# A change to a kernel

A Trainium2 kernel in Tile. Each change is traced through the code before it is run; then its result is given, and at the end why.

## The inputs

From the reference program:

~~~python
kernel_name = 'mk_prb_d1_jaxref_r8_d2275f'
_drawn_inputs = setup_inputs
def setup_inputs(seed: int=0):
    np.random.seed(seed)
    _w = jnp.asarray
    def _L0_attn_setup():
        import jax, jax.numpy as jnp
        import numpy as np
        B, S, E, H = (2, 256, 128, 8)
        DH = E // H
        F = DH // 2
        key = jax.random.key(seed)
        ks = jax.random.split(key, 7)
        sc = E ** (-0.5)
        return {'x': jax.random.normal(ks[0], (B, S, E), dtype=jnp.float32), 'Wq': jax.random.normal(ks[1], (E, E), dtype=jnp.float32) * sc, 'Wk': jax.random.normal(ks[2], (E, E), dtype=jnp.float32) * sc, 'Wv': jax.random.normal(ks[3], (E, E), dtype=jnp.float32) * sc, 'norm_w': jnp.ones((H, DH), dtype=jnp.float32), 'Wo': jax.random.normal(ks[4], (E, E), dtype=jnp.float32) * sc, 'bo': jnp.zeros((E,), dtype=jnp.float32), 'diff_weight': jnp.float32(0.2)}
    _L0_attn_in = _L0_attn_setup()
    def _L0_ffn_setup():
        import jax, jax.numpy as jnp
        import numpy as np
        D_MODEL, FF_DIM = (128, 256)
        N_SHARED, N_ROUTED, TOP_K = (1, 8, 2)
        BATCH, SEQ = (2, 256)
        key = jax.random.key(seed)
        ks = jax.random.split(key, 8)
        init = lambda k, shape: jax.random.normal(k, shape, jnp.float32) * 0.02
        x = jax.random.normal(ks[0], (BATCH, SEQ, D_MODEL), jnp.float32)
        Wg = init(ks[1], (D_MODEL, N_ROUTED))
        Ws1 = init(ks[2], (D_MODEL, FF_DIM))
        Ws3 = init(ks[3], (D_MODEL, FF_DIM))
        Ws2 = init(ks[4], (FF_DIM, D_MODEL))
        We1 = init(ks[5], (N_ROUTED, D_MODEL, FF_DIM))
        We3 = init(ks[6], (N_ROUTED, D_MODEL, FF_DIM))
        We2 = init(ks[7], (N_ROUTED, FF_DIM, D_MODEL))
        return {'x': x, 'Wg': Wg, 'Ws1': Ws1, 'Ws3': Ws3, 'Ws2': Ws2, 'We1': We1, 'We3': We3, 'We2': We2}
    _L0_ffn_in = _L0_ffn_setup()
    _d = {'L0_attn_x': _L0_attn_in['x'], 'L0_attn_Wq': _L0_attn_in['Wq'], 'L0_attn_Wk': _L0_attn_in['Wk'], 'L0_attn_Wv': _L0_attn_in['Wv'], 'L0_attn_norm_w': _L0_attn_in['norm_w'], 'L0_attn_Wo': _L0_attn_in['Wo'], 'L0_attn_bo': _L0_attn_in['bo'], 'L0_attn_diff_weight': _L0_attn_in['diff_weight'], 'L0_ffn_Wg': _L0_ffn_in['Wg'], 'L0_ffn_Ws1': _L0_ffn_in['Ws1'], 'L0_ffn_Ws3': _L0_ffn_in['Ws3'], 'L0_ffn_Ws2': _L0_ffn_in['Ws2'], 'L0_ffn_We1': _L0_ffn_in['We1'], 'L0_ffn_We3': _L0_ffn_in['We3'], 'L0_ffn_We2': _L0_ffn_in['We2']}
    _x0 = _d['L0_attn_x']
    _d['L0_attn_x'] = jax.random.normal(jax.random.fold_in(jax.random.key(seed), 1), (8, 512, 128), dtype=_x0.dtype)
    del _x0
    return _d
def setup_inputs(seed=0):
    import zlib
    import numpy as np
    out = dict(_drawn_inputs(seed))
    spreads = {'L0_attn_norm_w': (1.0, 0.2), 'L0_attn_bo': (0.0, 0.1)}
    factors = {'L0_ffn_Wg': 8.0,
     'L0_ffn_Ws1': 8.0,
     'L0_ffn_Ws3': 8.0,
     'L0_ffn_Ws2': 8.0,
     'L0_ffn_We1': 8.0,
     'L0_ffn_We3': 8.0,
     'L0_ffn_We2': 8.0}
    for name, (base, spread) in spreads.items():
        noise = np.random.default_rng([zlib.crc32(name.encode()), seed]).standard_normal(out[name].shape)
        drawn = base * np.exp(spread * noise) if base else spread * noise
        out[name] = jnp.asarray(drawn.astype(out[name].dtype))
    for name, factor in factors.items():
        out[name] = (out[name] * factor).astype(out[name].dtype)
    return out
~~~

## The kernel

This version passes the check below.

~~~python
from collections import deque
from contextlib import ExitStack
import concourse.bass as bass
import concourse.tile as tile
from concourse import mybir
from concourse.ap import dram_disjoint_views
from concourse.masks import make_identity, make_upper_triangular
from concourse._compat import with_exitstack
F32 = mybir.dt.float32
F32R = mybir.dt.float32r
I32 = mybir.dt.int32
AF = mybir.ActivationFunctionType
ALU = mybir.AluOpType
AX = mybir.AxisListType
PSUM = bass.MemoryType.PSUM
P = 128
H, DH, F = 8, 16, 8
LN_EPS = 1e-05
RMS_EPS = 1.1920928955078125e-07
TOP_K, N_SHARED = 2, 1
HH = 2 * H
STACK = 4 * F
SHIFT = STACK
WHOLE = 64
@with_exitstack
def kernel_body(
    ctx: ExitStack,
    tc: tile.TileContext,
    x: bass.AP,
    Wq: bass.AP,
    Wk: bass.AP,
    Wv: bass.AP,
    norm_w: bass.AP,
    Wo: bass.AP,
    bo: bass.AP,
    diff_weight: bass.AP,
    Wg: bass.AP,
    Ws1: bass.AP,
    Ws3: bass.AP,
    Ws2: bass.AP,
    We1: bass.AP,
    We3: bass.AP,
    We2: bass.AP,
    out: bass.AP,
):
    nc = tc.nc
    B, S, E = x.shape
    NT = S // P
    NE, _, FF = We1.shape
    NF = FF // P
    OUT_SCALE = 0.5 / (N_SHARED + TOP_K)
    TILES = B * NT
    BLOCKS = TOP_K * TILES + NE
    QUAD = 4
    QUADS = BLOCKS // QUAD
    assert BLOCKS % QUAD == 0
    const = ctx.enter_context(tc.tile_pool(name="const", bufs=1))
    p1 = ctx.enter_context(tc.tile_pool(name="p1", bufs=1))
    p2 = ctx.enter_context(tc.tile_pool(name="p2", bufs=2))
    p3 = ctx.enter_context(tc.tile_pool(name="p3", bufs=3))
    p4 = ctx.enter_context(tc.tile_pool(name="p4", bufs=4))
    p8 = ctx.enter_context(tc.tile_pool(name="p8", bufs=8))
    p9 = ctx.enter_context(tc.tile_pool(name="p9", bufs=9))
    ps_1 = ctx.enter_context(tc.tile_pool(name="ps_1", bufs=1, space=PSUM))
    ps_3 = ctx.enter_context(tc.tile_pool(name="ps_3", bufs=3, space=PSUM))
    dram = ctx.enter_context(tc.tile_pool(name="dram", bufs=1, space=bass.MemoryType.DRAM))
    def small_psum(name):
        return ps_3.tile([P, S], F32, tag="mm", name=name)
    def load_x(b, name, queue=nc.sync):
        xt = p9.tile([P, NT, E], F32, tag="x", name=f"{name}_{b}")
        queue.dma_start(out=xt, in_=x[b].rearrange("(p t) e -> p t e", t=NT))
        return xt
    xn = {0: load_x(0, "xn")}
    w_raw = const.tile([P, 4, E], F32, name="w_raw")
    for i, w in enumerate((Wq, Wk, Wv, Wo)):
        (nc.sync if i < 2 else nc.scalar).dma_start(out=w_raw[:, i, :], in_=w)
    for b in range(1, B):
        xn[b] = load_x(b, "xn", nc.scalar if b < 4 else nc.sync)
    ident = const.tile([P, P], F32, name="ident")
    make_identity(nc, ident)
    minus_half = const.tile([P, NT], F32, name="minus_half")
    nc.gpsimd.memset(minus_half, -0.5)
    zeros = const.tile([P, E], F32, name="zeros")
    nc.gpsimd.memset(zeros, 0.0)
    ones = const.tile([P, TILES * NE], F32, name="ones")
    wg = const.tile([P, NE], F32, name="wg")
    nc.sync.dma_start(out=wg, in_=Wg)
    LONG = H * S
    noughts = dram.tile([2, LONG], F32, name="noughts")
    dw = const.tile([P, 1], F32, name="dw")
    nw = const.tile([P, 1], F32, name="nw")
    bo_b = const.tile([P, E], F32, name="bo_b")
    s1 = const.tile([P, FF], F32, name="s1")
    s3 = const.tile([P, FF], F32, name="s3")
    s2 = const.tile([P, NF, E], F32, name="s2")
    def later_loads():
        nc.sync.dma_start(
            out=noughts.rearrange("a (p e) -> (a p) e", e=2 * LONG // P), in_=zeros[:, : 2 * LONG // P]
        )
        nc.sync.dma_start(out=dw, in_=diff_weight.partition_broadcast(P))
        nc.sync.dma_start(out=nw, in_=norm_w.rearrange("h (e o) -> (h e) o", o=1))
        nc.sync.dma_start(out=bo_b, in_=bo.partition_broadcast(P))
        nc.sync.dma_start(out=s1, in_=Ws1)
        nc.sync.dma_start(out=s3, in_=Ws3)
        nc.sync.dma_start(out=s2, in_=Ws2.rearrange("(c p) d -> p c d", p=P))
        nc.sync.dma_start(out=results[TOP_K * T + BLOCKS * P :, :], in_=zeros[0:1, :])
    WIDE = 2 * FF + NF * E
    experts = dram.tile([NE * P, WIDE], F32, name="experts")
    T = B * S
    tokens = dram.tile([T, E], F32, name="tokens")
    results = dram.tile([TOP_K * T + BLOCKS * P + 1, E], F32, name="results")
    rev = const.tile([P, NE], F32, name="rev")
    vals = []
    qst = []
    kst = []
    for i in range(2):
        vals.append(const.tile([P, NT, H, 32], F32, name=f"vals{i}"))
        qst.append(const.tile([P, H, S], F32R, name=f"qst{i}"))
        kst.append(const.tile([P, H, S], F32R, name=f"kst{i}"))
    nc.vector.memset(kst[0].bitcast(F32), 1.0)
    nc.gpsimd.memset(qst[0].bitcast(F32), 0.0)
    def later_constants():
        nc.gpsimd.memset(ones, 1.0)
        for e in range(NE):
            nc.gpsimd.memset(rev[:, e : e + 1], float(NE - e))
        for v in vals:
            nc.gpsimd.memset(v, 1.0)
    state = {b: {} for b in range(B)}
    gate = const.tile([P, TILES, NE], F32, name="gate")
    def norm(b):
        xt = xn[b]
        stats = p2.tile([P, NT, 6], F32, tag="stats", name=f"stats_{b}")
        both = p2.tile([P, NT, 2], F32, tag="both", name=f"both_{b}")
        for t in range(NT):
            nc.vector.bn_stats(stats[:, t, :], xt[:, t, :])
        for t in range(NT):
            nc.vector.bn_aggr(both[:, t, :], stats[:, t, :])
        rstd = p2.tile([P, NT], F32, tag="rstd", name=f"rstd_{b}")
        nc.vector.tensor_scalar(rstd, both[:, :, 1], LN_EPS, None, ALU.add)
        nc.gpsimd.tensor_tensor(rstd, rstd, minus_half, ALU.pow)
        yield
        for t in range(NT):
            nc.vector.tensor_scalar(
                xt[:, t, :], xt[:, t, :], both[:, t, 0:1], rstd[:, t : t + 1], ALU.subtract, ALU.mult
            )
        yield
    def keep_tokens(b):
        nc.sync.dma_start(
            out=tokens[b * S : (b + 1) * S, :].rearrange("(p t) e -> p t e", t=NT), in_=xn[b]
        )
    def turn(b):
        px = small_psum(f"px_{b}")
        for t in range(NT):
            nc.tensor.transpose(px[:, t * P : (t + 1) * P], xn[b][:, t, :], ident)
        xnT = p3.tile([P, S], F32, tag="xnT", name=f"xnT_{b}")
        return xnT, px
    pg = ps_1.tile([P, TILES * NE], F32, tag="av", name="pg")
    def gates(b, xnT):
        for t in range(NT):
            i = b * NT + t
            nc.tensor.matmul(
                pg[:, i * NE : (i + 1) * NE], xnT[:, t * P : (t + 1) * P], wg, start=True, stop=True
            )
    share = const.tile([P, TOP_K, TILES], F32, name="share")
    expert_of = const.tile([P, BLOCKS], I32, name="expert_of")
    tokens_at = const.tile([P, BLOCKS], mybir.dt.uint32, name="tokens_at")
    results_at = const.tile([P, BLOCKS], mybir.dt.uint32, name="results_at")
    def route():
        numbers, own, spare = (counted[n] for n in ("numbers", "own", "spare"))
        wide = [P, TILES, NE]
        def temp(name, shape=wide):
            return const.tile(shape, F32, name=name)
        place = const.tile([P, TOP_K, TILES], I32, name="place")
        pauses = 0
        def pause():
            nonlocal pauses
            if pauses % 2 == 0:
                yield 0, 0
            yield ("soon", "late")[pauses % 2]
            pauses += 1
        yield from pause()
        nc.vector.tensor_scalar(gate, gate, 1.0, None, ALU.add)
        for half in range(2):
            yield from pause()
            some = gate[:, half * TILES // 2 : (half + 1) * TILES // 2, :]
            nc.vector.reciprocal(some, some)
        rest, at = temp("rest"), temp("at")
        picked = temp("picked", [P, TOP_K, TILES, NE])
        first = temp("first", [P, TILES])
        left = gate
        for k in range(TOP_K):
            yield from pause()
            top = share[:, k, :]
            nc.vector.tensor_reduce(top, left, AX.X, ALU.max)
            nc.vector.tensor_tensor(at, left, top.unsqueeze(2).to_broadcast(wide), ALU.is_equal)
            yield from pause()
            nc.vector.tensor_tensor(at, at, rev.unsqueeze(1).to_broadcast(wide), ALU.mult)
            nc.vector.tensor_reduce(first, at, AX.X, ALU.max)
            nc.vector.tensor_tensor(
                picked[:, k], at, first.unsqueeze(2).to_broadcast(wide), ALU.is_equal
            )
            if k == 0:
                nc.vector.scalar_tensor_tensor(rest, picked[:, 0], -2.0, gate, ALU.mult, ALU.add)
                left = rest
        nc.vector.tensor_tensor(at, picked[:, 0], picked[:, 1], ALU.add)
        yield 0.9, 1
        flat = at.rearrange("p t e -> p (t e)")
        pc = small_psum("pc")
        n = TILES * NE
        nc.tensor.matmul(pc[:, :n], before, flat, start=True, stop=True)
        nc.tensor.matmul(pc[:, n : 2 * n], ones[:, :P], flat, start=True, stop=True)
        yield "soon"
        total = temp("total", [P, TILES])
        nc.vector.tensor_tensor(total, share[:, 0, :], share[:, 1, :], ALU.add)
        nc.vector.reciprocal(total, total)
        for k in range(TOP_K):
            nc.vector.scalar_tensor_tensor(
                share[:, k, :], share[:, k, :], OUT_SCALE, total, ALU.mult, ALU.mult
            )
        yield "late"
        pauses = 0
        counts = temp("counts", [P, NE, TILES])
        nc.vector.tensor_copy(
            counts, pc[:, n : 2 * n].rearrange("p (t e) -> p e t", e=NE)
        )
        ends = p2.tile([P, NE, TILES], F32, tag="h", name="ends")
        nc.vector.tensor_tensor_scan(
            ends.rearrange("p e t -> p (e t)"),
            ones,
            counts.rearrange("p e t -> p (e t)"),
            0.0,
            ALU.mult,
            ALU.add,
        )
        yield from pause()
        nc.vector.tensor_tensor(counts, ends, counts, ALU.subtract)
        begin = temp("begin", [P, NE])
        nc.vector.tensor_copy(begin, counts[:, :, 0])
        count = temp("count", [P, NE])
        nc.vector.tensor_tensor(count, ends[:, :, TILES - 1], begin, ALU.subtract)
        yield from pause()
        steps = temp("steps", [P, TILES])
        nc.vector.tensor_scalar(steps, numbers[:, :TILES], float(P), None, ALU.mult)
        full = rest.rearrange("p t e -> p (t e)").rearrange("p (e t) -> p e t", e=NE)
        nc.vector.tensor_tensor(
            full,
            count.unsqueeze(2).to_broadcast([P, NE, TILES]),
            steps.unsqueeze(1).to_broadcast([P, NE, TILES]),
            ALU.is_gt,
        )
        used = temp("used", [P, NE])
        nc.vector.tensor_reduce(used, full, AX.X, ALU.add)
        behind = temp("behind", [P, NE])
        nc.vector.tensor_tensor_scan(behind, ones[:, :NE], used, 0.0, ALU.mult, ALU.add)
        yield 0, 0
        yield "soon"
        past = p2.tile([P, BLOCKS, NE - 1], F32, tag="th", name="past")
        nc.vector.tensor_tensor(
            past,
            numbers[:, :BLOCKS].unsqueeze(2).to_broadcast([P, BLOCKS, NE - 1]),
            behind[:, : NE - 1].unsqueeze(1).to_broadcast([P, BLOCKS, NE - 1]),
            ALU.is_ge,
        )
        owner = temp("owner", [P, BLOCKS])
        nc.vector.tensor_reduce(owner, past, AX.X, ALU.add)
        nc.vector.tensor_copy(expert_of, owner)
        yield "late"
        nc.vector.tensor_tensor(behind, behind, used, ALU.subtract)
        nc.vector.scalar_tensor_tensor(behind, behind, float(P), begin, ALU.mult, ALU.subtract)
        nc.vector.tensor_tensor(
            counts, counts, behind.unsqueeze(2).to_broadcast([P, NE, TILES]), ALU.add
        )
        nc.vector.tensor_tensor(
            at,
            counts.rearrange("p e t -> p t e"),
            pc[:, :n].rearrange("p (t e) -> p t e", e=NE),
            ALU.add,
        )
        pauses = 0
        for k in range(TOP_K):
            yield from pause()
            nc.vector.tensor_tensor(picked[:, k], picked[:, k], at, ALU.mult)
            nc.vector.tensor_reduce(first, picked[:, k], AX.X, ALU.add)
            nc.vector.tensor_copy(place[:, k, :], first)
        yield from pause()
        part = const.tile([P, TOP_K, TILES], I32, name="part")
        nc.vector.tensor_scalar(part, place, 7, None, ALU.logical_shift_right)
        block = temp("block", [P, TOP_K, TILES])
        nc.vector.tensor_copy(block, part)
        nc.vector.tensor_scalar(part, place, P - 1, None, ALU.bitwise_and)
        inner = temp("inner", [P, TOP_K, TILES])
        nc.vector.tensor_copy(inner, part)
        pi = small_psum("pi")
        GROUP = 4
        groups = [(k, g) for k in range(TOP_K) for g in range(0, TILES, GROUP)]
        size = [P, GROUP, BLOCKS]
        begun = 0
        def count_in(here, what):
            nonlocal begun
            for t in range(GROUP):
                nc.tensor.matmul(
                    pi[:, :BLOCKS],
                    here[:, t, :],
                    what[:, t, :],
                    start=(begun == 0),
                    stop=(begun == TOP_K * TILES - 1),
                )
                begun += 1
        def ones_of(k, g):
            gs = slice(g, g + GROUP)
            here = p2.tile([P, GROUP, P], F32, tag="th", name=f"here_{k}_{g}")
            nc.vector.tensor_tensor(
                here,
                numbers[:, :P].unsqueeze(1).to_broadcast([P, GROUP, P]),
                inner[:, k, gs].unsqueeze(2).to_broadcast([P, GROUP, P]),
                ALU.is_equal,
            )
            yield
            what = p2.tile([P, GROUP, BLOCKS], F32, tag="h", name=f"what_{k}_{g}")
            for i, v in enumerate((block, own)):
                nc.vector.tensor_tensor(
                    what,
                    what if i else numbers[:, :BLOCKS].unsqueeze(1).to_broadcast(size),
                    v[:, k, gs].unsqueeze(2).to_broadcast(size),
                    (ALU.is_equal, ALU.mult)[i],
                )
            yield here, what
        def ones_aside(k, g):
            here, what = (p8.tile([P, WIDE], F32, tag="w", name=f"{n}_{k}_{g}") for n in ("here", "what"))
            here = here[:, : GROUP * P].rearrange("p (t s) -> p t s", s=P)
            what = what[:, : GROUP * BLOCKS].rearrange("p (t j) -> p t j", j=BLOCKS)
            for t in range(GROUP):
                at_t = slice(g + t, g + t + 1)
                nc.gpsimd.tensor_scalar(
                    here[:, t, :], numbers, inner[:, k, at_t], None, ALU.is_equal
                )
                nc.gpsimd.tensor_scalar(
                    what[:, t, :],
                    numbers[:, :BLOCKS],
                    block[:, k, at_t],
                    own[:, k, at_t],
                    ALU.is_equal,
                    ALU.mult,
                )
            return here, what
        aside = [ones_aside(*group) for group in groups[1::2][:2]]
        ahead = iter(groups[1::2][2:])
        for group in groups[::2]:
            yield 0, 0
            yield "soon"
            made = ones_of(*group)
            next(made)
            yield "late"
            here, what = next(made)
            yield 1.2, 0
            count_in(here, what)
            count_in(*aside.pop(0))
            yield "soon"
            later = next(ahead, None)
            if later:
                aside.append(ones_aside(*later))
        yield "late"
        mine = temp("mine", [P, BLOCKS])
        nc.vector.tensor_copy(mine, pi[:, :BLOCKS])
        other = temp("other", [P, BLOCKS])
        nc.vector.tensor_scalar(other, mine, float(T), float(-T), ALU.is_gt, ALU.mult)
        nc.vector.scalar_tensor_tensor(other, mine, -1.0, other, ALU.add, ALU.add)
        nc.vector.tensor_scalar(tokens_at, other, 0.0, None, ALU.max)
        nc.vector.tensor_scalar(other, mine, 0.5, None, ALU.is_lt)
        nc.vector.tensor_tensor(other, other, spare, ALU.mult)
        nc.vector.scalar_tensor_tensor(results_at, mine, -1.0, other, ALU.add, ALU.add)
        routed.append(True)
    blocks, done = {}, set()
    errands = deque()
    results_of = []
    routed = []
    stored = set()
    combined = []
    def prepare_dram():
        nc.gpsimd.dma_start(out=experts[:, 0:FF], in_=We1.rearrange("e p f -> (e p) f"))
        nc.gpsimd.dma_start(out=experts[:, FF : 2 * FF], in_=We3.rearrange("e p f -> (e p) f"))
        wide = experts.rearrange("(e p) f -> e p f", p=P)
        for c in range(NF):
            nc.gpsimd.dma_start(
                out=wide[:, :, 2 * FF + c * E : 2 * FF + (c + 1) * E],
                in_=We2[:, c * P : (c + 1) * P, :],
            )
    def fetch(q):
        xq = p2.tile([P, QUAD, E], F32, tag="xq", name=f"xq_{q}")
        ws = []
        blocks[q] = xq, ws
        def gather(n, w):
            j = q * QUAD + n
            nc.gpsimd.indirect_dma_start(
                out=xq[:, n, :],
                out_offset=None,
                in_=tokens[:, :],
                in_offset=bass.IndirectOffsetOnAxis(ap=tokens_at[:, j : j + 1], axis=0),
            )
            ws.append(w)
        for n in range(QUAD):
            yield 0, 0
            yield "late"
            w = p8.tile([P, WIDE], F32, tag="w", name=f"w_{q}_{n}")
            j = q * QUAD + n
            e = nc.values_load(
                expert_of[0:1, j : j + 1],
                engines=[mybir.EngineType.SP],
                min_val=0,
                max_val=NE - 1,
                skip_runtime_bounds_check_because="a count of NE - 1 comparisons",
            )
            nc.sync.dma_start(out=w, in_=experts[bass.ds(e * P, P), :])
            errands.append(lambda n=n, w=w: gather(n, w))
    def swiglu(products, tag, name):
        yield 1.75, 2
        ph, pl = products()
        yield "soon"
        th = p2.tile([P, S], F32, tag="th", name=f"th_{name}")
        nc.scalar.activation(th, ph, AF.Tanh, scale=0.5)
        nc.vector.scalar_tensor_tensor(th, th, 1.0, ph, ALU.add, ALU.mult)
        yield "late"
        h = p2.tile([P, S], F32, tag=tag, name=f"h_{name}")
        nc.vector.tensor_tensor(h, th, pl, ALU.mult)
        return h
    def expert(q):
        yield 0.45, 1
        xq, ws = blocks.pop(q)
        px = small_psum(f"pxq_{q}")
        for n in range(QUAD):
            nc.tensor.transpose(px[:, n * P : (n + 1) * P], xq[:, n, :], ident)
        yield "late"
        xT = p2.tile([P, S], F32, tag="xT", name=f"xT_{q}")
        nc.scalar.copy(xT, px)
        hs = []
        for c in range(NF):
            def products():
                pair = []
                for i in range(2):
                    ph = small_psum(f"ph_{q}_{c}_{i}")
                    for n in range(QUAD):
                        ns = slice(n * P, (n + 1) * P)
                        f = i * FF + c * P
                        nc.tensor.matmul(
                            ph[:, ns], ws[n][:, f : f + P], xT[:, ns], start=True, stop=True
                        )
                    pair.append(ph)
                return pair
            hs.append((yield from swiglu(products, "h", f"{q}_{c}")))
        yield 1.8, 1
        py = small_psum(f"py_{q}")
        for n in range(QUAD):
            ns = slice(n * P, (n + 1) * P)
            for c in range(NF):
                f = 2 * FF + c * E
                nc.tensor.matmul(
                    py[:, ns], hs[c][:, ns], ws[n][:, f : f + E], start=(c == 0), stop=(c == NF - 1)
                )
        yield "late"
        y = p2.tile([P, QUAD, E], F32, tag="y", name=f"y_{q}")
        nc.scalar.copy(y.rearrange("p n e -> p (n e)"), py)
        if not results_of:
            results_of.extend(dram_disjoint_views(results[:, :], BLOCKS))
        def scatter(n):
            j = q * QUAD + n
            nc.gpsimd.indirect_dma_start(
                out=results_of[j],
                out_offset=bass.IndirectOffsetOnAxis(ap=results_at[:, j : j + 1], axis=0),
                in_=y[:, n, :],
                in_offset=None,
            )
            if n == QUAD - 1:
                stored.add(q)
        for n in range(QUAD):
            errands.append(lambda n=n: scatter(n))
        done.add(q)
    def settle(b):
        st = state[b]
        st["sums"] = st.get("sums", 0) + 1
        if st["sums"] == 2:
            nc.sync.dma_start(out=out[b].rearrange("(p t) e -> p t e", t=NT), in_=st["r"])
            del state[b]
    def residual(b):
        st = state[b]
        r = st["r"] = load_x(b, "r")
        yield 0, 0
        yield "late"
        nc.gpsimd.tensor_tensor(r, r, bo_b.unsqueeze(1).to_broadcast([P, NT, E]), ALU.add)
    def combine(b):
        ys = []
        yield 0, 0
        yield "soon"
        r = state[b]["r"]
        for k in range(TOP_K):
            at = k * T + b * S
            y = p2.tile([P, NT, E], F32, tag="xq" if k else "y", name=f"ym_{b}_{k}")
            nc.sync.dma_start(
                out=y, in_=results[at : at + S, :].rearrange("(p t) e -> p t e", t=NT)
            )
            ys.append(y)
        combined.append(b)
        yield "late"
        for k, y in enumerate(ys):
            for t in range(NT):
                i = b * NT + t
                nc.vector.scalar_tensor_tensor(
                    r[:, t, :], y[:, t, :], share[:, k, i : i + 1], r[:, t, :], ALU.mult, ALU.add
                )
        settle(b)
    def prepare(b):
        st = state[b]
        yield 0.45, 1
        xnT, px = turn(b)
        st["xnT"] = xnT
        yield "late"
        nc.scalar.copy(xnT, px)
        yield 1.75, 2
        pqs = [small_psum(f"pq_{b}_{i}") for i in range(2)]
        for i in range(2):
            nc.tensor.matmul(
                pqs[i], w_c[:, i].rearrange("p i f u -> p (i f u)"), xnT, start=True, stop=True
            )
        parts = []
        for i in range(2):
            yield ("soon", "late")[i]
            upper = p1.tile([P, S], F32R, tag=f"upper{i}", name=f"upper_{b}_{i}")
            nc.scalar.copy(upper, pqs[i])
            lower = p1.tile([P, S], F32R, tag=f"lower{i}", name=f"lower_{b}_{i}")
            nc.vector.tensor_tensor(lower, pqs[i], upper.bitcast(F32), ALU.subtract)
            parts.append((upper, lower))
        q, k = qst[b % 2], kst[b % 2]
        if b > 1:
            for half in range(2):
                nc.sync.dma_start(
                    out=q[64 * half + SHIFT : 64 * half + SHIFT + 2]
                    .bitcast(F32)
                    .rearrange("p u s -> p (u s)"),
                    in_=noughts,
                )
        for part, i in ((0, 0), (0, 1), (1, 0), (1, 1)):
            dst = (q, k)[i]
            for s in range(2):
                row_of = (2 * part + s, part + 2 * s)[i]
                for half in range(2):
                    queue = nc.scalar if b == 0 and (part, i) == (0, 1) else nc.sync
                    queue.dma_start(
                        out=dst[64 * half + row_of : 64 * half + STACK : 4].bitcast(F32),
                        in_=parts[i][part][64 * half : 64 * half + 64, :].bitcast(F32),
                    )
        yield 0.9, 1
        pv = small_psum(f"pv_{b}")
        for t in range(NT):
            nc.tensor.matmul(
                pv[:, t * P : (t + 1) * P],
                xnT[:, t * P : (t + 1) * P],
                w_t[:, 0, :],
                start=True,
                stop=True,
            )
        yield "late"
        nc.scalar.copy(
            vals[b % 2].rearrange("p t h e -> p (t h) e")[:, :, 0:DH],
            pv.rearrange("p (n e) -> p n e", e=DH),
        )
    ROWS = [slice(WHOLE * i, WHOLE * (i + 1)) for i in range(2)]
    def maxima(b, w):
        q, k = qst[b % 2], kst[b % 2]
        most = p2.tile([P, NT, 2, 2], F32, tag="most", name=f"most_{b}_{w}")
        for u in range(2):
            for t in range(NT):
                free = (b, w) == (0, 0) or (b, w, u) == (0, 1, 0)
                tag = "sc" if free and t % 2 else "mx"
                sc = ps_1.tile([P, 2, S], F32, tag=tag, name=f"mx_{b}_{w}_{u}_{t}")
                for i in range(2):
                    nc.tensor.matmul(
                        sc[:, i, :],
                        q[ROWS[i], 2 * w + u, t * P : (t + 1) * P],
                        k[ROWS[i], 2 * w + u, :],
                        start=True,
                        stop=True,
                    )
                nc.vector.tensor_reduce(most[:, t, u, :], sc, AX.X, ALU.max, negate=True)
                yield
        parts = p2.tile([P, 2, 2, 2, NT], F32, tag="parts", name=f"parts_{b}_{w}")
        for i in range(2):
            m = most[:, :, :, i].rearrange("p t u -> p u t")
            nc.vector.tensor_copy(parts[:, i, 0].bitcast(F32R), m)
            nc.vector.tensor_tensor(parts[:, i, 1], m, parts[:, i, 0], ALU.subtract)
        n = 2 * 2 * 2 * NT
        state[b]["parts", w] = parts.rearrange("p i l u t -> p (i l u t)"), n
    def shift(b, w):
        q = qst[b % 2]
        yield 0.25, 1
        parts, n = state[b].pop(("parts", w))
        pm = small_psum(f"pm_{b}_{w}")
        nc.tensor.transpose(pm[:n, :P], parts, ident)
        yield "late"
        rows = p2.tile([n, P], F32, tag="rows", name=f"rows_{b}_{w}")
        nc.scalar.copy(rows, pm[:n, :P])
        for i in range(2):
            nc.sync.dma_start(
                out=q[64 * i + SHIFT : 64 * i + SHIFT + 2, 2 * w : 2 * w + 2, :].bitcast(F32),
                in_=rows[n // 2 * i : n // 2 * (i + 1), :],
            )
    def scores(b, w, c, u):
        sc = ps_1.tile([P, 2, S], F32, tag="sc", name=f"sc_{b}_{w}_{c}_{u}")
        for i in range(2):
            nc.tensor.matmul(
                sc[:, i, :],
                kst[b % 2][ROWS[i], 2 * w + u, c * P : (c + 1) * P],
                qst[b % 2][ROWS[i], 2 * w + u, :],
                start=True,
                stop=True,
            )
        pe = p4.tile([P, 2, S], F32, tag="pe", name=f"pe_{b}_{w}_{c}_{u}")
        nc.scalar.activation(pe, sc, AF.Exp, scale=F**-0.5)
        return pe
    def weigh(b, w, c, pes):
        st = state[b]
        if c == 0:
            st["av"] = ps_1.tile([P, S], F32, tag="av", name=f"av_{b}_{w}")
        for u in range(2):
            for i in range(2):
                g = 2 * u + i
                nc.tensor.matmul(
                    st["av"][32 * g : 32 * g + 32, :],
                    vals[b % 2][:, c, 2 * w + u, :],
                    pes[u][:, i, :],
                    start=(c == 0),
                    stop=(c == NT - 1),
                )
        if c == NT - 1:
            ov = st["ov", w] = p2.tile([P, S], F32, tag="ov", name=f"ov_{b}_{w}")
            nc.scalar.activation(ov, st["av"], AF.Identity, scale=sides)
    def shared(b):
        st = state[b]
        hs = []
        for c in range(NF):
            def products():
                pair = []
                for i, w in enumerate((s1, s3)):
                    ph = small_psum(f"ps_{b}_{c}_{i}")
                    nc.tensor.matmul(
                        ph, w[:, c * P : (c + 1) * P], st["xnT"], start=True, stop=True
                    )
                    pair.append(ph)
                return pair
            hs.append((yield from swiglu(products, "hs", f"s_{b}_{c}")))
        st["h"] = hs
    def fold(b, w):
        st = state[b]
        yield 0.45, 1
        if w == 0:
            st["o"] = p2.tile([P, NT, H, DH], F32, tag="o", name=f"o_{b}")
        ov = st.pop(("ov", w))
        po = small_psum(f"po_{b}_{w}")
        for t in range(NT):
            nc.tensor.transpose(po[:, t * P : (t + 1) * P], ov[:, t * P : (t + 1) * P], ident)
        yield "late"
        pn = po.rearrange("p (n r) -> p n r", r=32)
        n = 4 * NT
        rec = p2.tile([P, n], F32, tag="rec", name=f"rec_{b}_{w}")
        nc.vector.reciprocal(rec, pn[:, :, DH])
        on = p2.tile([P, n, DH], F32, tag="on", name=f"on_{b}_{w}")
        nc.vector.tensor_tensor(
            on, pn[:, :, 0:DH], rec.unsqueeze(2).to_broadcast([P, n, DH]), ALU.mult
        )
        half = on.rearrange("p (t u i) e -> p t u i e", u=2, i=2)
        nc.gpsimd.tensor_tensor(
            st["o"][:, :, 2 * w : 2 * w + 2, :], half[:, :, :, 0], half[:, :, :, 1], ALU.add
        )
        st["folds"] = st.get("folds", 0) + 1
    def conclude(b):
        st = state[b]
        yield 0, 0
        yield "late"
        o = st["o"].rearrange("p t h e -> p t (h e)")
        sq = p1.tile([P, NT, E], F32, tag="sq", name=f"sq_{b}")
        rms = p2.tile([P, NT], F32, tag="rms", name=f"rms_{b}")
        for t in range(NT):
            nc.scalar.activation(sq[:, t, :], o[:, t, :], AF.Square, accum_out=rms[:, t : t + 1])
        nc.vector.tensor_scalar(rms, rms, 1.0 / E, RMS_EPS, ALU.mult, ALU.add)
        nc.gpsimd.tensor_tensor(rms, rms, minus_half, ALU.pow)
        yield 0, 0
        yield "late"
        for t in range(NT):
            nc.scalar.activation(o[:, t, :], o[:, t, :], AF.Identity, scale=rms[:, t : t + 1])
        yield 0.45, 1
        pn = small_psum(f"pn_{b}")
        for t in range(NT):
            nc.tensor.transpose(pn[:, t * P : (t + 1) * P], o[:, t, :], ident)
        yield "late"
        oT = p1.tile([P, S], F32, tag="oT", name=f"oT_{b}")
        nc.scalar.activation(oT, pn, AF.Identity, scale=nw_s)
        yield 1.35, 1
        pz = small_psum(f"pz_{b}")
        h0, h1 = st["h"]
        for t in range(NT):
            if t == NT // 2:
                yield "soon"
                yield 1.35, 0
            ts = slice(t * P, (t + 1) * P)
            for i, (left, right) in enumerate(((h0, s2[:, 0, :]), (h1, s2[:, 1, :]), (oT, w_t[:, 1, :]))):
                nc.tensor.matmul(pz[:, ts], left[:, ts], right, start=(i == 0), stop=(i == 2))
        yield "late"
        r = st["r"]
        nc.vector.tensor_tensor(r, pz.rearrange("p (t e) -> p t e", e=E), r, ALU.add)
        settle(b)
    STEPS = 4 * NT
    AHEAD = 12
    MIX = 26
    EACH = 4.9
    ROOM = 2.25
    BANKS = 3
    jobs = []
    class Job:
        def __init__(self, first, last, pieces, part, ready):
            self.first, self.last, self.left, self.part, self.ready = first, last, pieces, part, ready
            self.next = None
            self.must = False
        def go(self):
            self.next = next(self.part, None)
            if not isinstance(self.next, str):
                self.left -= 1
    def job(first, last, pieces, part, ready=None):
        jobs.append(Job(first, last, pieces, part, ready or (lambda: True)))
    job(0, 22, 27, route())
    for b in range(B):
        at = STEPS * b
        st = state[b]
        if b == 1:
            job(0, 6, 3, prepare(b))
        elif b > 1:
            job(at - 16, at - 10, 3, prepare(b))
        job(at + 6, at + 17, 2, shared(b))
        job(at + 3, at + 4, 1, residual(b))
        for w in range(4):
            job(at + 4 * w + 5, at + 4 * w + 6, 1, fold(b, w), lambda st=st, w=w: ("ov", w) in st)
            if b or w:
                job(at + 4 * w - 2, at + 4 * w - 2, 1, shift(b, w))
                jobs[-1].must = True
        job(at + 18, at + 24, 5, conclude(b), lambda st=st: st.get("folds") == 4 and "h" in st)
    for q in range(QUADS):
        at = int(MIX + EACH * q)
        job(at - 5, at - 2, QUAD, fetch(q), lambda q=q: routed and (q < 2 or q - 2 in done))
        job(at, at + 6, 4, expert(q), lambda q=q: len(blocks.get(q, ((), ()))[1]) == QUAD)
    for b in range(B):
        at = int(MIX + EACH * QUADS + 5)
        job(at, at + b + 1, 1, combine(b), lambda b=b: stored == set(range(QUADS)) and len(combined) + 1 >= b)
    def run(part):
        for _ in part:
            pass
    before = const.tile([P, P], F32, name="before")
    counted = {}
    def count_up():
        make_upper_triangular(nc, before, diag=False)
        for name, shape, pattern, base, step in (
            ("numbers", [P, P], [[1, P]], 0, 0),
            ("own", [P, TOP_K, TILES], [[T, TOP_K], [S, B], [1, NT]], 1, NT),
            ("spare", [P, BLOCKS], [[P, BLOCKS]], TOP_K * T + 1, 1),
        ):
            whole = const.tile(shape, I32, name=f"{name}_i")
            nc.gpsimd.iota(whole, pattern, base=base, channel_multiplier=step)
            t = counted[name] = const.tile(shape, F32, name=name)
            nc.gpsimd.tensor_copy(t, whole)
    tiles = iter([(b, w, n) for b in range(B) for w in range(4) for n in range(8)])
    streams = {}
    def next_maxima(n):
        for _ in range(n):
            found = next(tiles, None)
            if found is None:
                return
            b, w, k = found
            if k == 0:
                streams[b, w] = maxima(b, w)
            next(streams[b, w])
            if k == 7:
                run(streams.pop((b, w)))
    with tc.manual_schedule():
        norms = {b: norm(b) for b in range(B)}
        next(norms[0])
        pw = small_psum("pw")
        for i in range(4):
            nc.tensor.transpose(pw[:, i * P : (i + 1) * P], w_raw[:, i, :], ident)
        w_c = const.tile([P, 2, 2, F, H], F32, name="w_c")
        for i in range(2):
            nc.vector.tensor_copy(
                w_c[:, i],
                pw[:, i * P : (i + 1) * P].rearrange("p (u i f) -> p i f u", i=2, f=F),
            )
        w_t = const.tile([P, 2, E], F32, name="w_t")
        nc.scalar.copy(w_t.rearrange("p i e -> p (i e)"), pw[:, 2 * P :])
        run(norms[0])
        first = prepare(0)
        next(first)
        next(first)
        next(first)
        next(norms[1])
        next(first)
        later_constants()
        run(norms[1])
        px = {1: turn(1)}
        next(norms[2])
        next(first)
        next(first)
        run(norms[2])
        run(first)
        later_loads()
        count_up()
        gates(0, state[0]["xnT"])
        for b in range(1, B):
            xnT, p = px.pop(b)
            nc.scalar.copy(xnT, p)
            if b + 2 < B:
                next(norms[b + 2])
            if b + 1 < B:
                px[b + 1] = turn(b + 1)
            if b + 2 < B:
                run(norms[b + 2])
            gates(b, xnT)
        nc.scalar.activation(gate.rearrange("p t e -> p (t e)"), pg, AF.Exp, scale=-1.0)
        next_maxima(8)
        run(shift(0, 0))
        for b in range(B):
            keep_tokens(b)
        sides = const.tile([P, 1], F32, name="sides")
        nc.vector.memset(sides, 1.0)
        for i in (32, 96):
            nc.vector.tensor_scalar(sides[i : i + DH], dw[i : i + DH], -1.0, None, ALU.mult)
        keep = const.tile([P, 1], F32, name="keep")
        nc.vector.tensor_scalar(keep, dw, -1.0, 1.0, ALU.mult, ALU.add)
        nw_s = const.tile([P, 1], F32, name="nw_s")
        nc.vector.tensor_scalar(nw_s, nw, keep, None, ALU.mult)
        nc.gpsimd.tensor_scalar(bo_b, bo_b, keep, None, ALU.mult)
        nc.gpsimd.tensor_scalar(s2, s2, OUT_SCALE, None, ALU.mult)
        nc.gpsimd.memset(qst[1].bitcast(F32), 0.0)
        nc.gpsimd.memset(kst[1].bitcast(F32), 1.0)
        prepare_dram()
        next_maxima(AHEAD - 8)
        def pieces(step):
            room, banks = ROOM if step < total else 99.0, BANKS - (step < 24)
            begun = []
            for j in sorted(jobs, key=lambda j: (not j.must, j.last - j.left, j.first)):
                if step < j.first or (j.next is None and not j.ready()):
                    continue
                j.next = j.next or next(j.part)
                cost, need = j.next
                late = step > j.last - j.left
                if need > banks or (cost > room + 0.5 * late and cost > 0 and not (late and begun == [])):
                    continue
                j.go()
                room -= cost
                banks -= need
                begun.append(j)
            return begun
        def follow(begun, when):
            for j in begun:
                if j.next == when:
                    j.go()
                    if j.next is None:
                        jobs.remove(j)
        total = STEPS * B
        pes = last = None
        step = 0
        while step < total + 1 or jobs or errands:
            for second_half in range(2):
                if step < total:
                    b, r = divmod(step, STEPS)
                    w, c = divmod(r, NT)
                    pe = scores(b, w, c, second_half)
                    pes = [pe] if not second_half else pes + [pe]
                next_maxima(1)
                if errands:
                    errands.popleft()()
                if not second_half:
                    begun = pieces(step)
                    follow(begun, "soon")
                else:
                    follow(begun, "late")
                    if last is not None:
                        weigh(*last)
                    last = (b, w, c, pes) if step < total else None
            step += 1
_INS = [
    "L0_attn_x",
    "L0_attn_Wq",
    "L0_attn_Wk",
    "L0_attn_Wv",
    "L0_attn_norm_w",
    "L0_attn_Wo",
    "L0_attn_bo",
    "L0_attn_diff_weight",
    "L0_ffn_Wg",
    "L0_ffn_Ws1",
    "L0_ffn_Ws3",
    "L0_ffn_Ws2",
    "L0_ffn_We1",
    "L0_ffn_We3",
    "L0_ffn_We2",
]
_OUTS = [((8, 512, 128), "float32")]
def kernel(**inputs):
    import numpy as _np
    import concourse.bacc as _bacc
    import concourse.tile as _tile
    from concourse import mybir as _mybir
    from concourse.bass_utils import run_bass_kernel_spmd as _run
    nc = _bacc.Bacc("TRN2", target_bir_lowering=False, num_devices=1)
    arrays, args = {}, []
    for name in _INS:
        a = _np.ascontiguousarray(inputs[name])
        arrays[f"in_{name}_dram"] = a
        args.append(
            nc.dram_tensor(
                f"in_{name}_dram", a.shape, _mybir.dt.from_np(a.dtype), kind="ExternalInput"
            ).ap()
        )
    for i, (shape, dtype) in enumerate(_OUTS):
        dt = _mybir.dt.from_np(_np.dtype(dtype))
        args.append(nc.dram_tensor(f"out_{i}_dram", shape, dt, kind="ExternalOutput").ap())
    with _tile.TileContext(nc) as tc:
        kernel_body(tc, *args)
    r = _run(nc, [arrays], core_ids=[0])
    got = tuple(r.results[0][f"out_{i}_dram"] for i in range(len(_OUTS)))
    return got[0]
~~~

## The check

Each version is built for the chip and then run in the instruction-level simulator with its race detector on. The run must end, and the outputs must be finite and agree with the reference within bounds. A version can fail by a data race, a semaphore race, a deadlock, NaN or inf, wrong values, a read of memory that it has not written, or a refusal by the build. The simulator fills memory that was never written with NaN and refuses most reads of bytes that still belong to an earlier tile. Tile gives a tile its slot at its first write; tiles of one tag take their slots in the order in which the code first writes them, while other ready work may be reordered; a deadlock over slots is found when the kernel is built. The race detector takes semaphore waits and drains, with what follows from them, as order. Queue order serves between TensorE's matmuls and transposes, except in the row-tile case below; on another engine it does not order a compute instruction's write after an earlier compute instruction's read, whatever the distance. It also counts as data races, when nothing orders them, two engines on one PSUM bank and 32-partition quadrant, reads included; two matmuls from different row tiles of one tiling mode into one bank and quadrant; and two Pool instructions in which different Q7 cores both read or both write the same 16 partitions, the cores being counted from each operand's start partition. A wait on an engine's compute instruction covers its earlier compute instructions. Most reads of SBUF or PSUM bytes last written under another tensor's name are refused, padding included.

## Change 1, to the kernel above

~~~diff
--- before.py
+++ after.py
@@ -291,6 +291,7 @@
         inner = temp("inner", [P, TOP_K, TILES])
         nc.vector.tensor_copy(inner, part)
         pi = small_psum("pi")
+        held.append(pi)
         GROUP = 4
         groups = [(k, g) for k in range(TOP_K) for g in range(0, TILES, GROUP)]
         size = [P, GROUP, BLOCKS]
@@ -369,12 +370,15 @@
         nc.vector.tensor_scalar(other, mine, 0.5, None, ALU.is_lt)
         nc.vector.tensor_tensor(other, other, spare, ALU.mult)
         nc.vector.scalar_tensor_tensor(results_at, mine, -1.0, other, ALU.add, ALU.add)
+        held.pop()
         routed.append(True)
     blocks, done = {}, set()
     errands = deque()
     results_of = []
-    routed = []
+    routed, fetched = [], []
     stored = set()
+    over = []
+    held = []
     combined = []
     def prepare_dram():
         nc.gpsimd.dma_start(out=experts[:, 0:FF], in_=We1.rearrange("e p f -> (e p) f"))
@@ -412,6 +416,7 @@
             )
             nc.sync.dma_start(out=w, in_=experts[bass.ds(e * P, P), :])
             errands.append(lambda n=n, w=w: gather(n, w))
+        fetched.append(q)
     def swiglu(products, tag, name):
         yield 1.75, 2
         ph, pl = products()
@@ -698,11 +703,14 @@
         for t in range(NT):
             if t == NT // 2:
                 yield "soon"
+                held.append(pz)
                 yield 1.35, 0
+                held.pop()
             ts = slice(t * P, (t + 1) * P)
             for i, (left, right) in enumerate(((h0, s2[:, 0, :]), (h1, s2[:, 1, :]), (oT, w_t[:, 1, :]))):
                 nc.tensor.matmul(pz[:, ts], left[:, ts], right, start=(i == 0), stop=(i == 2))
         yield "late"
+        over.append(b)
         r = st["r"]
         nc.vector.tensor_tensor(r, pz.rearrange("p (t e) -> p t e", e=E), r, ALU.add)
         settle(b)
@@ -732,7 +740,7 @@
             job(0, 6, 3, prepare(b))
         elif b > 1:
             job(at - 16, at - 10, 3, prepare(b))
-        job(at + 6, at + 17, 2, shared(b))
+        job(at + 5, at + 13, 2, shared(b), lambda b=b: len(over) == b)
         job(at + 3, at + 4, 1, residual(b))
         for w in range(4):
             job(at + 4 * w + 5, at + 4 * w + 6, 1, fold(b, w), lambda st=st, w=w: ("ov", w) in st)
@@ -742,7 +750,7 @@
         job(at + 18, at + 24, 5, conclude(b), lambda st=st: st.get("folds") == 4 and "h" in st)
     for q in range(QUADS):
         at = int(MIX + EACH * q)
-        job(at - 5, at - 2, QUAD, fetch(q), lambda q=q: routed and (q < 2 or q - 2 in done))
+        job(at - 5, at - 2, QUAD, fetch(q), lambda q=q: routed and len(fetched) == q and (q < 2 or q - 2 in done))
         job(at, at + 6, 4, expert(q), lambda q=q: len(blocks.get(q, ((), ()))[1]) == QUAD)
     for b in range(B):
         at = int(MIX + EACH * QUADS + 5)
@@ -838,7 +846,7 @@
         prepare_dram()
         next_maxima(AHEAD - 8)
         def pieces(step):
-            room, banks = ROOM if step < total else 99.0, BANKS - (step < 24)
+            room, banks = ROOM if step < total else 99.0, BANKS - len(held)
             begun = []
             for j in sorted(jobs, key=lambda j: (not j.must, j.last - j.left, j.first)):
                 if step < j.first or (j.next is None and not j.ready()):
~~~

### Trace

1. The hunks in diff order.
   - `route`: `held.append(pi)` after `pi` is named, `held.pop()` at its end. `pi` is one bank of tag "mm".
   - New lists: `fetched`, `over`, `held`.
   - `fetch`: appends q to `fetched` at its end.
   - `conclude`: `held` carries `pz` between its two halves; `over` gets b after the last `pz` matmul.
   - `shared(b)`: window (at+6, at+17) becomes (at+5, at+13), gated by `len(over) == b`. This touches tags "mm", "th", "hs".
   - `fetch(q)` is gated by `len(fetched) == q`. This touches tags "w", "xq".
   - `pieces`: banks become `BANKS - len(held)` instead of `BANKS - (step < 24)`.

2. PSUM: "av" takes 1 bank, "mx" 2, "sc" 2 and "mm" 3, which makes 8. No instruction, operand or tile shape is new. Only the order of emission changes, so the dangers are slot deadlock, a job emitted too late or too early, and a stuck Python loop.

3. Names: `held`, `over` and `fetched` are made before any generator body using them runs, since `route()` and the others start only inside the main loop. The `b` in the new lambda is bound by `b=b`. Both pushes have one pop, and only the length is used, so the interleaving of `pi` and `pz` is harmless.

4. Which "mm" tiles outlive a step? `pi` and the half-finished `pz` are now counted. `pc` is not: it is written after `yield 0.9, 1` and last read by the `at` addition at a "late" two pieces later. The old `step < 24` covered it. Can four tiles be live now?

5. First steps (room 2.25, 3 banks).
   - Step 0: route and `prepare(1)` (0.45, 1).
   - Step 1: `prepare(1)` (1.75, 2).
   - Step 2: `shift(0,1)` and `prepare(1)` (0.9, 1).
   - Step 3: route and residual.
   - Step 4: `pc` alone.
   - Step 5: route (0,0); `fold(0,0)` (0.45, 1) leaves room 1.8 and 2 banks; `shared(0)` now has first=5 and asks 1.75 and 2, so it begins. `po`, `ph` and `pl` are written beside the live `pc`: four tiles on three slots.
   - Step 6: `shift(0,2)` leaves room 2.0 and 2 banks; `shared(0)` begins its second pair. `pm`, `ph`, `pl` and `pc`: four again.

6. Does that deadlock? In step 5 `pc`, `po` and `ph` fill the slots, and `pl`'s matmul waits on TensorE. `po` is read only at "late", after the second half's exp and maxima, which need TensorE work queued behind `pl`; `pc` is later still. Those two cannot free `pl`. `ph` can: its readers come at "soon", `nc.scalar.activation(th, ph, AF.Tanh, scale=0.5)` and `nc.vector.scalar_tensor_tensor(th, th, 1.0, ph, ...)`.

7. What stands before those readers? On ScalarE, the first-half exp, whose scores precede `pl`. Its `pe` slot held a tile of step 3, weighed in step 4. On VectorE, the first-half maxima reduction, with matmuls before `pl`, and route's "soon" work on `counts`, `ends` and `begin`, all in SBUF by step 4. None needs `pl`, so `ph` is released and `pl` takes its bank.

8. This needs slots from a free pool rather than strict rotation. The passing code shows it: `pi` stays live for some fourteen steps while many "mm" tiles come and go, which rotation over three slots could not serve. Step 6 is the same: `pm` and `ph` take the slots that `po` and the old `pl` left at step 5's "late", and the new `pl` follows the new `ph`. The result is a stall. It remains a risk if the builder's manual order were strict across engines, which the printed lines do not show.

9. Other tags near there. "th" (2 slots): `th_s_0_0` at step 5 is read at its "late"; at step 6 `past` and then `th_s_0_1` follow, with `past` read at once by `owner`. The later `here` tiles live from one odd step to the next even step's `count_in`, leaving a slot for one `th`. "hs": `shared(b)` begins only once `conclude(b-1)` has emitted its last matmul on the old pair, so its writes no longer precede those reads in code.

10. Can the gate lock the loop? `conclude(b)` needs `"h" in st`, hence `shared(b)`, which needs b entries in `over`. With b=0 the length is 0 and it starts; each conclude then lets one more through. The length cannot pass b before `shared(b)` runs. The fetch chain likewise: q=0 starts with an empty list, and each end appends one. `fetch(q)` needs q-2 done, and `expert(q-2)` depends only on its own fetch.

11. The middle trip, where banks are fewest. Does `prepare(2)` finish before its consumers? Maxima tile 64 is emitted at step (64-12)/2 = 26.
    - Step 16: `prepare(2)` 0.45 beside route's 1.2.
    - Step 17: `fold(0,3)` leaves 1 bank, so it waits. Step 18: `shift(1,1)` leaves 1 again.
    - Step 19: 2 banks, 1.75 begins. Step 20: 0.9 fits in 1.05. It ends at step 20, before 26, and its overwrite of `qst[0]` comes after the scores of b=0 ended at step 15.

12. `conclude(0)`: pieces at 18, 19 and 21. At 22 only 0.8 room is left. `pz`'s first half comes at 23. At step 24 `held` has `pi` and `pz`, so there is 1 bank; route takes 1.2, and conclude is late (24 > 23), so 1.35 ≤ 1.05 + 0.5 passes. `over` becomes [0], route ends and `held` is empty. `shared(1)` may start at 25. Banks never fall below 1, so a `must` shift, which needs 1, is never refused.

13. Later trips: `prepare(3)` has key 35 and must be done by step 42. Load per 16 steps is about 18.8 for experts, 3.1 prepare, 3.5 shared, 1.8 folds, 1.0 shifts and 3.2 conclude: 31 of 36. Serial fetches take 4 steps against 4.9 per quad, so experts keep pace. After step 24 the only tile crossing steps is `pz`, which is counted, so later four-tile cases vanish.

14. The last trip: after step 128 room is 99 but banks remain 3 less held. `combine` still waits for all of `stored`, and `fetch(17)` follows `fetch(16)`. The `w` slots (8) hold two quads, since q waits for q-2 in `done`.

15. Weighing: the riskiest new access is `pl` at steps 5 and 6 beside the uncounted `pc`. It closes by the "soon" readers of `ph`, which depend on nothing queued behind `pl`. A build-time slot deadlock is the leading alternative, followed by a prepare pushed past its maxima (wrong values). The forecast is a pass.

Verdict before the run: it passes the check (chance of passing: 75 in 100).

### Result

The version passed the check. It also gave the right result on a Trainium2 chip.

## Why change 1 passed

A near version deadlocked:

~~~text
DeadlockException: Deadlock detected!
Tile po_4_1_4169 (needed by I-4170, InstMatmult from kernel.py::659) is waiting for a slot of tag 'mm' of pool 'ps_3' (bufs=3); all of that tag's slots are held by pm_4_3_4158, py_8_4160, pz_3_4018.
If the tiles on a line above must be live at the same time, raise bufs= for their tag or give some of them another tag.
  line 922, in kernel: with _tile.TileContext(nc) as tc:
~~~

From that version to this one:

~~~diff
--- before.py
+++ after.py
@@ -292,4 +292,5 @@
         nc.vector.tensor_copy(inner, part)
         pi = small_psum("pi")
+        held.append(pi)
         GROUP = 4
         groups = [(k, g) for k in range(TOP_K) for g in range(0, TILES, GROUP)]
@@ -370,4 +371,5 @@
         nc.vector.tensor_tensor(other, other, spare, ALU.mult)
         nc.vector.scalar_tensor_tensor(results_at, mine, -1.0, other, ALU.add, ALU.add)
+        held.pop()
         routed.append(True)
     blocks, done = {}, set()
@@ -376,4 +378,6 @@
     routed, fetched = [], []
     stored = set()
+    over = []
+    held = []
     combined = []
     def prepare_dram():
@@ -700,9 +704,12 @@
             if t == NT // 2:
                 yield "soon"
+                held.append(pz)
                 yield 1.35, 0
+                held.pop()
             ts = slice(t * P, (t + 1) * P)
             for i, (left, right) in enumerate(((h0, s2[:, 0, :]), (h1, s2[:, 1, :]), (oT, w_t[:, 1, :]))):
                 nc.tensor.matmul(pz[:, ts], left[:, ts], right, start=(i == 0), stop=(i == 2))
         yield "late"
+        over.append(b)
         r = st["r"]
         nc.vector.tensor_tensor(r, pz.rearrange("p (t e) -> p t e", e=E), r, ALU.add)
@@ -734,5 +741,5 @@
         elif b > 1:
             job(at - 16, at - 10, 3, prepare(b))
-        job(at + 5, at + 13, 2, shared(b))
+        job(at + 5, at + 13, 2, shared(b), lambda b=b: len(over) == b)
         job(at + 3, at + 4, 1, residual(b))
         for w in range(4):
@@ -840,5 +847,5 @@
         next_maxima(AHEAD - 8)
         def pieces(step):
-            room, banks = ROOM if step < total else 99.0, BANKS - (step < 24)
+            room, banks = ROOM if step < total else 99.0, BANKS - len(held)
             begun = []
             for j in sorted(jobs, key=lambda j: (not j.must, j.last - j.left, j.first)):
~~~

The bank budget could most easily have broken in `conclude`. `pz` keeps its "mm" slot between its two halves, while the second half asks `yield 1.35, 0`, no bank.

The near version counted `BANKS - (step < 24)`. Its message shows `pm_4_3`, `py_8` and `pz_3` holding all three slots while `po_4_1` waits. By the job windows `shift(4, 3)` starts no earlier than step 74, so the budget was 3: one each for `pm`, `py` and `po`, with `pz_3` uncounted. `pm` and `py` are read only at "late", likely behind a second-half exp whose scores queue behind `po` on TensorE; `pz_3` still needs its own later matmuls. Nothing can free a slot.

Here `held.append(pz)` runs at "soon", before the next step's budget, and `BANKS - len(held)` leaves 2. With `pm` and `py` begun, `need > banks` refuses `po` for that step. `held.pop()` comes with the second half, whose own step was still budgeted with `pz` counted.

`pc` remains uncounted at steps 5 and 6, but the fourth tile there is `pl`, and `ph` has "soon" readers that do not depend on it. The rule, from the code and the message: every tile of the budgeted tag that is live across steps must be counted, or the tag given more `bufs=` or the tile another tag, unless a slot frees without the waiting write.

The trace in hindsight. The forecast was right. Steps 12 and 13 decided it: `pi` and `pz` both held leave 1 bank at step 24, and `pz` is afterwards the only "mm" tile crossing steps, and counted. Steps 5 to 7 correctly found four tiles around `pc` and the early release of `ph`. Recounted: tile 64 at step 26, tile 96 at step 42, load about 31.3 of 36, 18 quads.

Step 7 is wrong in one detail that changes nothing: `begin` is not in SBUF by step 4, since it is written in that same "soon" of step 5, from `counts`, and so still needs nothing queued behind `pl`. Step 8 rested partly on inference about the builder's slot choice and manual order; the passing build settles that doubt for this kernel. Step 15 ranked `pl` as riskiest, whereas the near version's run broke on the uncounted `pz`, which step 13 had closed.

To carry over. When a hand-written scheduler budgets PSUM slots per step, list each tile that stays live between steps and check that it is counted. For any uncounted one, check that some other slot is freed by a reader not queued behind the waiting matmul.
